# A change to a kernel

A Trainium2 kernel in raw Bass. Each change is traced through the code before it is run; then its result is given, and at the end why.

## The inputs

From the reference program:

~~~python
kernel_name = 'mk_xattn_ffn_d2_seqx_r4_fa2ed1'
~~~

The reference program's inputs, by name, type and shape:

~~~text
x: float32 [4, 1024, 256]
ctx_768: float32 [4, 77, 192]
mask_BxS2_bk0: bool [4, 77]
mask_BxS2_bf1: bool [4, 77]
L0_xattn_ln_x_g: float32 [192]
L0_xattn_ln_x_b: float32 [192]
L0_xattn_ln_l_g: float32 [256]
L0_xattn_ln_l_b: float32 [256]
L0_xattn_qn_g: float32 [64]
L0_xattn_kn_g: float32 [64]
L0_xattn_Wq: float32 [256, 256]
L0_xattn_Wkv: float32 [512, 192]
L0_xattn_Wlkv: float32 [512, 256]
L0_xattn_Wo: float32 [256, 256]
L0_xattn_bo: float32 [256]
L0_ffn_router_w: float32 [8, 256]
L0_ffn_w1: float32 [8, 1024, 256]
L0_ffn_b1: float32 [8, 1024]
L0_ffn_w2: float32 [8, 256, 1024]
L0_ffn_b2: float32 [8, 256]
L1_xattn_Wq: float32 [256, 256]
L1_xattn_Wk: float32 [192, 256]
L1_xattn_Wv: float32 [192, 256]
L1_xattn_Wo: float32 [256, 256]
L1_ffn_gate_w: float32 [256, 8]
L1_ffn_w1: float32 [8, 256, 512]
L1_ffn_w2: float32 [8, 256, 512]
L1_ffn_w3: float32 [8, 512, 256]
~~~

## The kernel

This version passes the check below. Parts that the changes do not touch are left out, as marked.

~~~python
from contextlib import ExitStack
import concourse.bass as bass
from concourse import mybir
F32 = mybir.dt.float32
F16 = mybir.dt.float16
I32 = mybir.dt.int32
U32 = mybir.dt.uint32
U8 = mybir.dt.uint8
ALU = mybir.AluOpType
ACT = mybir.ActivationFunctionType
AX = mybir.AxisListType
P = 128
B = 4
S = 1024
T = B * S // P
TB = S // P
D = 256
# ... lines 18 to 27 left out
E = 8
F0, F1 = 1024, 512
WS = 64.0
class Names:
    pass
class Mem:
    def __init__(self, nc, stack):
        self.nc, self.stack = nc, stack
    def sb(self, name, shape, dt=F32):
        return self.stack.enter_context(self.nc.sbuf_tensor(name, shape, dt))
    def ps(self, name, shape, dt=F32):
        return self.stack.enter_context(self.nc.psum_tensor(name, shape, dt))
    def sem(self, name):
        return self.stack.enter_context(self.nc.semaphore(name))
def setup(nc, mem, g, a):
    g.x = mem.sb("x_sb", [P, T, D])
    g.ident = mem.sb("ident", [P, P])
    g.ident16 = mem.sb("ident16", [P, P], F16)
    g.ones = mem.sb("ones", [P, P])
    g.neghalf = mem.sb("neghalf", [P, 64])
    g.ctxT = mem.sb("ctxT", [P, 2, B, MP])
    g.mean = mem.sb("mean", [P, T])
    g.rstd = mem.sb("rstd", [P, T])
    g.gain = mem.sb("gain", [P, HD0])
    g.shift = mem.sb("shift", [P, B + 1])
# ... lines 53 to 59 stand in the diff
def attention0_inputs(nc, g, a):
    with ExitStack() as st:
        m = Mem(nc, st)
        ctx = m.sb("ctx", [M, B, DC])
        zc = m.sb("zc", [M, B, DC])
        stats = m.sb("stats_c", [M, B, 6])
        mv = m.sb("mv_c", [M, B, 2])
# ... lines 67 to 76 left out
        khl = m.sb("khl_c", [M, B * H0, 3, HD0], F16)
        mask = m.sb("mask_c", [M, B], U8)
        gq = m.sb("gq_row", [P, HD0])
        gk = m.sb("gk_row", [P, HD0])
        gabs = m.sb("gabs", [P, 1])
        kv = m.ps("kv_c", [M, B, 2 * D])
        tr = m.ps("tr_c", [P, 4, 512])
        ld_ctx, ld_w, ld_g = m.sem("ld_ctx"), m.sem("ld_wkv"), m.sem("ld_g")
        v_step, p_step = m.sem("c_v_step"), m.sem("c_p_step")
# ... lines 86 to 97 stand in the diff
                             a["x"][i * S:(i + 1) * S, :].rearrange("(t p) d -> p t d", p=P)).then_inc(g.x_in, 16)
        @block.scalar
        def _(act):
            act.preload_act_table_set("natural_log_exp_and_others")
            act.dma_start(wkv[:, 0, :], a["WkvT"][0:P, :]).then_inc(ld_w, 16)
            act.dma_start(wkv[0:DC - P, 1, :], a["WkvT"][P:DC, :]).then_inc(ld_w, 16)
            for v, dst in ((a["ln_x_g"], gx), (a["ln_x_b"], bx)):
# ... lines 105 to 110 left out
            act.copy(g.ctxT[:, 0, :, 0:M], tr[:, 0, 0:B * M].rearrange("p (b m) -> p b m", b=B)).then_inc(ev, 1)
            act.copy(g.ctxT[0:DC - P, 1, :, 0:M],
# ... lines 113 to 115 left out
            act.activation(lnT[:, 0], tr[:, 2, 0:B * M].rearrange("p (b m) -> p b m", b=B), ACT.Identity,
                           bias=bx[:, 0:1], scale=gx[:, 0:1]).then_inc(ev, 1)
            act.activation(lnT[0:DC - P, 1], tr[0:DC - P, 3, 0:B * M].rearrange("p (b m) -> p b m", b=B),
                           ACT.Identity, bias=bx[0:DC - P, 1:2], scale=gx[0:DC - P, 1:2]).then_inc(ev, 1)
            act.wait_ge(kv_done, 1)
            act.activation(sq[:], kv[:, :, 0:D], ACT.Square).then_inc(sq_done, 1)
            act.copy(g.vctx[:], kv[:, :, D:2 * D]).then_inc(sq_done, 1)
            act.wait_ge(v_step, 16)
            act.copy(khl[:, :, 0:3:2, :], kn[:].rearrange("p (h o) d -> p h o d", o=1).to_broadcast([M, B * H0, 2, HD0])
                     ).then_inc(hi_done, 1)
            act.wait_ge(kt_done, 1)
            t16 = tr[:].bitcast(F16)
            for n in range(4):
                act.copy(g.kctx[:, n // 2, (n % 2) * 8:(n % 2) * 8 + 8, 0:M],
                         t16[:, n, 0:8 * MP].rearrange("p (h m) -> p h m", h=8)[:, :, 0:M]).then_inc(kt_ev, 1)
# ... lines 131 to 137 stand in the diff
            pool.memset(g.neghalf[:], -0.5).then_inc(g.consts, 1)
            pool.wait_ge(p_step, 2)
            for t in (g.ident, g.ident16):
                pool.affine_select(out=t[:], in_=t[:], compare_op=ALU.not_equal, fill=1.0, base=0,
                                   pattern=[[-1, P]], channel_multiplier=1).then_inc(g.consts, 1)
            pool.wait_ge(g.consts, 4)
            pool.wait_ge(v_step, 9)
            pool.tensor_tensor(rstd[:], ve[:], g.neghalf[0:M, 0:B], ALU.pow).then_inc(p_step, 1)
# ... lines 146 to 151 stand in the diff
            for b in range(B):
                dve.bn_stats(stats[:, b, :], ctx[:, b, :]).then_inc(v_step, 1)
            dve.wait_ge(v_step, 4)
            for b in range(B):
                dve.bn_aggr(mv[:, b, :], stats[:, b, :]).then_inc(v_step, 1)
            dve.wait_ge(v_step, 8)
            dve.tensor_scalar(ve[:], mv[:, :, 1], LN_EPS, None, ALU.add).then_inc(v_step, 1)
            dve.wait_ge(p_step, 3)
            for b in range(B):
                dve.tensor_scalar(zc[:, b, :], ctx[:, b, :], mv[:, b, 0:1], rstd[:, b:b + 1],
                                  ALU.subtract, ALU.mult).then_inc(v_step, 1)
            dve.wait_ge(sq_done, 1)
            dve.tensor_reduce(ss[:], sq[:].rearrange("p b (h d) -> p (b h) d", d=HD0), AX.X,
                              ALU.add).then_inc(v_step, 1)
            dve.wait_ge(v_step, 14)
            dve.tensor_scalar(ss[:], ss[:], 1.0 / HD0, RMS_EPS ** 2, ALU.mult, ALU.max).then_inc(v_step, 1)
            dve.wait_ge(p_step, 4)
            dve.wait_ge(sq_done, 2)
            dve.tensor_tensor(kn[:].rearrange("p (b h) d -> p b h d", b=B),
                              kv[:, :, 0:D].rearrange("p b (h d) -> p b h d", d=HD0),
                              rn[:].rearrange("p (b h o) -> p b h o", b=B, o=1).to_broadcast([M, B, H0, HD0]),
                              ALU.mult).then_inc(v_step, 1)
            dve.wait_ge(ld_g, 16 * 7)
            dve.scalar_tensor_tensor(g.gain[:], gq[:], SCALE0, gk[:], ALU.mult, ALU.mult).then_inc(v_step, 1)
# ... lines 176 to 178 left out
            dve.tensor_scalar(g.shift[:, B:B + 1], gabs[:], -float(HD0), None, ALU.mult).then_inc(v_step, 1)
            dve.tensor_scalar(g.shift[0:M, 0:B], mask[:], 1.0, -MASKED, ALU.subtract, ALU.mult).then_inc(v_step, 1)
            dve.wait_ge(v_step, 20)
            dve.tensor_scalar(g.shift[0:M, 0:B], g.shift[0:M, 0:B], g.shift[0:M, B:B + 1], None,
                              ALU.add).then_inc(v_step, 1)
            dve.wait_ge(hi_done, 1)
            dve.tensor_tensor(khl[:, :, 1, :], kn[:], khl[:, :, 0, :], ALU.subtract).then_inc(v_step, 1)
            dve.wait_ge(v_step, 22)
        @block.tensor
        def _(pe):
# ... lines 189 to 205 left out
            pe.wait_ge(hi_done, 1)
# ... lines 207 to 213 left out
def token_stats(nc, g, phase, eps_twice):
    with ExitStack() as st:
# ... lines 216 to 222 left out
        def _(dve):
            dve.wait_ge(g.x_in, 16 * B)
            with dve.Fori(0, T) as t:
                dve.bn_stats(stats[:, bass.ds(t, 1), :], g.x[:, bass.ds(t, 1), :]).then_inc(v_step, 1)
            dve.wait_ge(v_step, T)
            dve.tensor_tensor(tmp[:, 0, :], stats[:, :, 1], stats[:, :, 4], ALU.add).then_inc(v_step, 1)
            dve.tensor_tensor(tmp[:, 1, :], stats[:, :, 1], stats[:, :, 4], ALU.subtract).then_inc(v_step, 1)
            dve.tensor_tensor(tmp[:, 2, :], stats[:, :, 2], stats[:, :, 5], ALU.add).then_inc(v_step, 1)
            dve.wait_ge(v_step, T + 3)
            dve.tensor_scalar(g.mean[:], tmp[:, 0, :], 0.5, None, ALU.mult).then_inc(v_step, 1)
            dve.tensor_tensor(tmp[:, 3, :], tmp[:, 1, :], tmp[:, 1, :], ALU.mult).then_inc(v_step, 1)
            dve.wait_ge(v_step, T + 5)
            dve.scalar_tensor_tensor(tmp[:, 0, :], tmp[:, 3, :], D / 4, tmp[:, 2, :], ALU.mult, ALU.add).then_inc(v_step, 1)
            dve.wait_ge(v_step, T + 6)
            grow, eps = (1.0 + LN_EPS, LN_EPS ** 2) if eps_twice else (1.0, LN_EPS)
            dve.tensor_scalar(ve[:], tmp[:, 0, :], grow / D, eps, ALU.mult, ALU.add).then_inc(v_step, 1)
# ... lines 239 to 243 left out
def attention0(nc, g, a):
# ... lines 245 to 248 left out
    with ExitStack() as st:
# ... lines 250 to 260 left out
        hl = m.sb("hl0", [P, 2, 2 * H0, 3, HD0], F16)
# ... lines 262 to 280 left out
        py = hi[:, 1, :].rearrange("p (c d) -> p c d", c=2)
        ld = m.sem("l_ld")
        z_done, t1_done, e1_done, mm_done = m.sem("l_z"), m.sem("l_t1"), m.sem("l_e1"), m.sem("l_mm")
        sq_done, v_ev, ss_done, rn_done, qk_done = m.sem("l_sq"), m.sem("l_v"), m.sem("l_ss"), m.sem("l_rn"), m.sem("l_qk")
        hi_done, lo_done, t3_done, e3_act, e3_dve = m.sem("l_hi"), m.sem("l_lo"), m.sem("l_t3"), m.sem("l_e3a"), m.sem("l_e3v")
# ... lines 286 to 291 left out
        def _(sp):
            for k in range(2):
                sp.dma_start(w[:, k, :], a["WqkvT"][k * P:(k + 1) * P, :]).then_inc(ld, 16)
            sp.dma_start(gl[:], a["ln_l_g"].rearrange("(k p) -> p k", p=P), allow_slow_non_contiguous=True).then_inc(ld, 16)
            sp.dma_start(bl[:], a["ln_l_b"].rearrange("(k p) -> p k", p=P), allow_slow_non_contiguous=True).then_inc(ld, 16)
            sp.dma_start(bo[:], a["bo"].partition_broadcast(P)).then_inc(ld, 16)
            sp.dma_start(wo[:], a["WoT"].rearrange("(k p) n -> p k n", p=P)).then_inc(ld, 16)
# ... lines 299 to 302 left out
        def _(pe):
            pe.wait_ge(ld, LOADS)
# ... lines 305 to 321 left out
            def turn(t, i, later):
                pe.wait_ge(hi_done, t + 1)
                pe.wait_ge(lo_done, t + 1)
# ... lines 325 to 410 left out
        def _(act):
            act.wait_ge(ld, LOADS)
            def first(t, i, second):
# ... lines 414 to 416 left out
                for k in range(2):
                    last = act.activation(lnT[:, i, k, :], zT[i][:, k, :], ACT.Identity, bias=bl[:, k:k + 1],
                                          scale=gl[:, k:k + 1])
                last.then_inc(e1_done, 1)
            def norm(t0, l, i, second):
# ... lines 422 to 426 left out
                act.copy(v[:, bass.ds(l, 1), :], pv[i].rearrange("p (o d) -> p o d", o=1)).then_inc(v_ev, 1)
            def high(t, i, second):
                act.wait_ge(n_done, t + 1)
                if second:
                    act.wait_ge(t3_done, t - 1)
                act.copy(hl[:, i, :, 0:3:2, :],
                         qk[:, i].rearrange("p (h o) d -> p h o d", o=1).to_broadcast([P, 2 * H0, 2, HD0])).then_inc(hi_done, 1)
            def out(t0, l):
                t = t0 + l
                act.wait_ge(t3_done, t + 1)
                act.copy(kT[:, 1, :, bass.ds(l * P, P)], t3[:, 1, 0:H0, :]).then_inc(e3_act, 1)
            with act.Fori(0, B) as b:
# ... lines 439 to 453 left out
                for n in range(STEPS):
# ... lines 455 to 464 left out
                    bias = g.shift[:, B:B + 1] if k < TB else cshift[:]
                    act.activation(pr[0:r, n % 4], sc[0:r, n % 2], ACT.Exp, bias=bias).then_inc(e_done, 1)
        def sum_up(eng, sem, j, b, n):
# ... lines 468 to 470 left out
            eng.wait_ge(e_done, STEPS * b + n + 1)
            if k == 1:
                if u >= 2:
                    eng.wait_ge(den_done, UNITS * b + u - 1)
                eng.tensor_tensor(acc[:, u % 2, j, :], pr[:, (n - 1) % 4, j, :], pr[:, n % 4, j, :],
                                  ALU.add).then_inc(sem, 1)
            else:
                eng.wait_ge(sem, TB * (UNITS * b + u) + k - 1)
                r = rows(k)
                eng.tensor_tensor(acc[0:r, u % 2, j, :], acc[0:r, u % 2, j, :], pr[0:r, n % 4, j, :],
                                  ALU.add).then_inc(sem, 1)
        @block.gpsimd
        def _(pool):
            pool.wait_ge(ld, LOADS)
            def root(t, i):
# ... lines 486 to 489 left out
                pool.tensor_tensor(xt, xt, bo[:], ALU.add).then_inc(bo_done, 1)
            with pool.Fori(0, B) as b:
                pool.wait_ge(mm_done, b * TB + 1)
                pool.tensor_copy(cshift[:], g.shift[0:M, bass.ds(b, 1)]).then_inc(vc_done, 1)
                pool.tensor_copy(v[0:M, TB, :], g.vctx[:, bass.ds(b, 1), :].rearrange("p o d -> p (o d)")).then_inc(vc_done, 1)
# ... lines 495 to 500 left out
        def _(dve):
            def center(t, i, second):
                if second:
                    dve.wait_ge(t1_done, t - 1)
                dve.tensor_scalar(z[:, i:i + 1, :], g.x[:, bass.ds(t, 1), :], g.mean[:, bass.ds(t, 1)],
                                  g.rstd[:, bass.ds(t, 1)], ALU.subtract, ALU.mult).then_inc(z_done, 1)
            def norm(t, i, second):
                dve.wait_ge(sq_done, t + 1)
                dve.tensor_reduce(ss[:, i, :], sq[:, i, :].rearrange("p (h d) -> p h d", d=HD0), AX.X,
                                  ALU.add).then_inc(ss_done, 1)
                dve.wait_ge(ss_done, 2 * t + 1)
                dve.tensor_scalar(ss[:, i, :], ss[:, i, :], 1.0 / HD0, RMS_EPS ** 2, ALU.mult, ALU.max).then_inc(ss_done, 1)
                dve.wait_ge(rn_done, t + 1)
                if second:
                    dve.wait_ge(hi_done, t - 1)
                dve.tensor_tensor(qk[:, i], pqk[i].rearrange("p (h d) -> p h d", d=HD0),
                                  rn[:, i, :].rearrange("p (h o) -> p h o", o=1).to_broadcast([P, 2 * H0, HD0]),
                                  ALU.mult).then_inc(qk_done, 1)
                dve.wait_ge(qk_done, t + 1)
                dve.tensor_tensor(qk[:, i, 0:H0, :], qk[:, i, 0:H0, :],
                                  g.gain[:].rearrange("p (o d) -> p o d", o=1).to_broadcast([P, H0, HD0]),
                                  ALU.mult).then_inc(n_done, 1)
                dve.wait_ge(hi_done, t + 1)
                dve.tensor_tensor(hl[:, i, :, 1, :], qk[:, i], hl[:, i, :, 0, :], ALU.subtract).then_inc(lo_done, 1)
            def out(t0, l):
# ... lines 526 to 528 left out
                dve.tensor_copy(kT[:, 0, :, bass.ds(l * P, P)], t3[:, 0, H0:, :]).then_inc(e3_dve, 1)
            def normalise(b, u):
# ... lines 531 to 535 left out
                dve.tensor_tensor(oT[:, pair, :], po[u % 2], rden[:], ALU.mult).then_inc(o_done, 1)
            def residual(b, half):
                for r in range(2):
# ... lines 539 to 541 left out
                    dve.tensor_tensor(xt, xt, py, ALU.add).then_inc(x_done, 1)
            with dve.Fori(0, B) as b:
# ... lines 544 to 547 left out
                with dve.Fori(1, TB // 2) as n:
# ... lines 549 to 561 left out
                    if u > 0 and k == 2:
                        normalise(b, u - 1)
                    if u == 2 and k == 7:
                        residual(b, 0)
                normalise(b, UNITS - 1)
                residual(b, 1)
            dve.wait_ge(x_done, UNITS * B)
# ... lines 569 to 577 stand in the diff
        n_max = max(dst.shape[3] for dst, _ in parts)
        stage = m.sb(g.name("stage"), [P, 4, n_max])
        ld = [m.sem(g.name(f"w_ld{i}")) for i in range(4)]
        hi_done, lo_done = m.sem(g.name("w_hi")), m.sem(g.name("w_lo"))
        block = st.enter_context(nc.Block())
        work = [(dst, src, e) for dst, src in parts for e in range(E)]
        @block.sync
        def _(sp):
            for i, (dst, src, e) in enumerate(work):
                if i >= 4:
                    sp.wait_ge(lo_done, i - 3)
                v = src(e)
                sp.dma_start(stage[:, i % 4, 0:dst.shape[3]].rearrange("p (k n) -> p k n", k=v.shape[1]),
                             v).then_inc(ld[i % 4], 16)
        @block.scalar
        def _(act):
            for i, (dst, src, e) in enumerate(work):
                act.wait_ge(ld[i % 4], 16 * (i // 4 + 1))
                act.mul(dst[:, 0, e, :], stage[:, i % 4, 0:dst.shape[3]], WS).then_inc(hi_done, 1)
        @block.vector
        def _(dve):
            for i, (dst, src, e) in enumerate(work):
                dve.wait_ge(hi_done, i + 1)
                dve.scalar_tensor_tensor(dst[:, 1, e, :], stage[:, i % 4, 0:dst.shape[3]], WS, dst[:, 0, e, :],
                                         ALU.mult, ALU.subtract).then_inc(lo_done, 1)
            dve.wait_ge(lo_done, len(work))
def route(nc, g, a, gate):
    with ExitStack() as st:
        m = Mem(nc, st)
        nm = g.name
        z = m.sb(nm("z"), [P, 2, D])
        zhl = m.sb(nm("zhl"), [P, T, 2 * D], F16)
        zTs = m.sb(nm("zTs"), [P, 2, 2, P])
# ... lines 611 to 614 left out
        lg, l2, oh0, oh1, wk, wk2, ex = (m.sb(nm(f"r{i}"), [P, T, E]) for i in range(7))
        m0, m1, r0, e1, sm, den, pf = (m.sb(nm(f"c{i}"), [P, T]) for i in range(7))
        cnt, cumt, base = (m.sb(nm(f"e{i}"), [P, E]) for i in range(3))
        cnti, cntj = (m.sb(nm(f"ei{i}"), [P, E], I32) for i in range(2))
        tef = m.sb(nm("tef"), [1, NT])
        pz = [m.ps(nm(f"pz{i}"), [P, 4, P]) for i in range(2)]
# ... lines 621 to 623 left out
        ld, z_done, hi_done, lo_done = m.sem(nm("ld")), m.sem(nm("z_")), m.sem(nm("hi")), m.sem(nm("lo"))
# ... lines 625 to 628 left out
        def _(sp):
            sp.dma_start(gw[:], gate.rearrange("(k p) e -> p k e", p=P)).then_inc(ld, 16)
        @block.gpsimd
        def _(pool):
# ... lines 633 to 639 left out
            pool.wait_ge(lo_done, T)
            pool.wait_ge(g.cleared, 16)
# ... lines 642 to 647 left out
        def _(pe):
            pe.wait_ge(ld, 16)
# ... lines 650 to 675 left out
            pe.matmul(ptot[:, 0:T * E], g.ones[:], sel, start=True, stop=True).then_inc(rk_done, 1)
        @block.scalar
        def _(act):
            def high(t, i, second):
                act.wait_ge(z_done, t + 1)
                act.copy(zhl[:, bass.ds(t, 1), 0:D], z[:, i:i + 1, :]).then_inc(hi_done, 1)
                act.wait_ge(t_done, t + 1)
                if second:
                    act.wait_ge(lg_done, t - 1)
                act.copy(zTs[:, i], pz[i][:, 0:2, :]).then_inc(ev, 1)
# ... lines 686 to 691 left out
            act.activation(ex[:], l2[:], ACT.Exp).then_inc(ex_done, 1)
# ... lines 693 to 698 left out
        def _(dve):
            def center(t, i, second):
                if second:
                    dve.wait_ge(t_done, t - 1)
                    dve.wait_ge(hi_done, t - 1)
                    dve.wait_ge(lo_done, t - 1)
                dve.tensor_scalar(z[:, i:i + 1, :], g.x[:, bass.ds(t, 1), :], g.mean[:, bass.ds(t, 1)],
                                  g.rstd[:, bass.ds(t, 1)], ALU.subtract, ALU.mult).then_inc(z_done, 1)
            def low(t, i):
                dve.wait_ge(hi_done, t + 1)
                dve.tensor_tensor(zhl[:, bass.ds(t, 1), D:], z[:, i:i + 1, :], zhl[:, bass.ds(t, 1), 0:D],
                                  ALU.subtract).then_inc(lo_done, 1)
# ... lines 711 to 720 left out
            def step(ins):
                n[0] += 1
                ins.then_inc(v_step, 1)
                dve.wait_ge(v_step, n[0])
# ... lines 725 to 727 left out
            for src, top, oh in ((lg, m0, oh0), (l2, m1, oh1)):
                step(dve.tensor_reduce(top[:], src[:], AX.X, ALU.max))
                step(dve.tensor_tensor(wk[:], src[:], over_e(top[:]), ALU.is_equal))
                step(dve.tensor_tensor(wk2[:], wk[:], over_t(rev[:]), ALU.mult))
                step(dve.tensor_reduce(r0[:], wk2[:], AX.X, ALU.max))
                step(dve.tensor_tensor(oh[:], over_t(rev[:]), over_e(r0[:]), ALU.is_equal))
                if src is lg:
                    step(dve.scalar_tensor_tensor(l2[:].rearrange("p t e -> p (t e)"), oh0[:].rearrange("p t e -> p (t e)"),
                                                  MASKED, lg[:].rearrange("p t e -> p (t e)"), ALU.mult, ALU.add))
            step(dve.tensor_tensor(wk[:], oh0[:], oh1[:], ALU.add))
            assert n[0] == CHOSEN
            step(dve.tensor_tensor(l2[:], lg[:], over_e(m0[:]), ALU.subtract))
            step(dve.tensor_tensor(sm[:], m1[:], m0[:], ALU.subtract))
            assert n[0] == SHIFTED
            dve.wait_ge(ex_done, 2)
            step(dve.tensor_reduce(den[:], ex[:], AX.X, ALU.add))
            step(dve.tensor_scalar(den[:], den[:], 1e-9, 1.0, ALU.mult, ALU.add))
            step(dve.tensor_tensor(den[:], den[:], e1[:], ALU.add))
            step(dve.reciprocal(g.wt[:, 0, :], den[:]))
            step(dve.tensor_tensor(g.wt[:, 1, :], g.wt[:, 0, :], e1[:], ALU.mult))
            dve.wait_ge(rk_done, 1)
            tot = ptot[:, 0:T * E].rearrange("p (t e) -> p t e", e=E)
            step(dve.tensor_copy(ex[:], tot))
            step(dve.tensor_scalar(wk2[:], ex[:], 0.0, 1.0, ALU.mult, ALU.add))
            for e in range(E):
                last = dve.tensor_tensor_scan(l2[:, :, e], wk2[:, :, e], ex[:, :, e], 0.0, ALU.mult, ALU.add)
# ... lines 754 to 765 stand in the diff
            for oh, pos in zip((oh0, oh1), g.pos):
                step(dve.tensor_tensor(wk2[:], oh[:], l2[:], ALU.mult))
                step(dve.tensor_reduce(pf[:], wk2[:], AX.X, ALU.add))
                step(dve.tensor_copy(pos[:], pf[:]))
            step(dve.tensor_tensor(tiles[:], tiles[:], over_t(cumt[0:1, :], NT, 1), ALU.is_ge))
            step(dve.tensor_reduce(tef[:], tiles[:], AX.X, ALU.add))
            step(dve.tensor_scalar(tef[:], tef[:], float(E - 1), None, ALU.min))
            step(dve.tensor_copy(g.expert[:], tef[:]))
            assert n[0] == ROUTED, n[0]
CHOSEN = 13
SHIFTED = 15
ROUTED = 49
def experts(nc, g, a, layer):
# ... lines 779 to 800 stand in the diff
        up_done, act_done, g_done = m.sem(nm("up")), m.sem(nm("act")), m.sem(nm("gd"))
# ... lines 802 to 833 stand in the diff
        def _(pe):
            def turn(i, s, half, early):
# ... lines 836 to 918 stand in the diff
            if layer == 0:
                dve.wait_ge(bld, 32)
# ... lines 921 to 971 stand in the diff
        nm = g.name
        R = 4
        rows = m.sb(nm("rows"), [P, R, 2, D])
        got = [m.sem(nm(f"got{i}")) for i in range(R)]
        added = m.sem(nm("added"))
        block = st.enter_context(nc.Block())
        @block.gpsimd
        def _(pool):
            for t in range(T):
                if t >= R:
                    pool.wait_ge(added, 2 * (t - R) + 2)
                for k in range(2):
                    pool.indirect_dma_start(rows[:, t % R, k, :], None, g.ys,
                                            bass.IndirectOffsetOnAxis(ap=g.pos[k][:, t:t + 1], axis=0)
                                            ).then_inc(got[t % R], 16)
        @block.vector
        def _(dve):
            for t in range(T):
                dve.wait_ge(got[t % R], 32 * (t // R + 1))
                for k in range(2):
                    if k:
                        dve.wait_ge(added, 2 * t + 1)
                    dve.scalar_tensor_tensor(g.x[:, t, :], rows[:, t % R, k, :], g.wt[:, k, t:t + 1], g.x[:, t, :],
                                             ALU.mult, ALU.add).then_inc(added, 1)
            dve.wait_ge(added, 2 * T)
def attention1_context(nc, g, a, at):
    with ExitStack() as st:
# ... lines 999 to 1008 left out
        ld, pool_done, mm_done, v_step, v_ev = m.sem("k_ld"), m.sem("k_pool"), m.sem("k_mm"), m.sem("k_v"), m.sem("k_vev")
# ... lines 1010 to 1012 left out
        def _(sp):
            for w, src in ((wk, a["Wk1"]), (wv, a["Wv1"])):
                sp.dma_start(w[:, 0, :], src[0:P, :]).then_inc(ld, 16)
                sp.dma_start(w[0:DC - P, 1, :], src[P:DC, :]).then_inc(ld, 16)
            sp.dma_start(mask8[:], a["mask1"].partition_broadcast(P)).then_inc(ld, 16)
            sp.dma_start(at.wq[:], a["Wq1"].rearrange("(k p) n -> p k n", p=P)).then_inc(ld, 16)
            sp.wait_ge(pool_done, 2)
            for h in range(H1):
                r = 32 * (h % 4)
                sp.dma_start(at.wo[r:r + HD1, h // 4, :], a["Wo1"][h * HD1:(h + 1) * HD1, :]).then_inc(wo_ld, 16)
            sp.wait_ge(wo_ld, 16 * H1)
# ... lines 1024 to 1033 left out
        def _(pe):
            pe.wait_ge(ld, 16 * 6)
# ... lines 1036 to 1045 left out
        def _(act):
            act.wait_ge(mm_done, 1)
            act.wait_ge(pool_done, 1)
            for b in range(B):
                act.copy(at.v[:, b, :, 0:HD1], pv[:, b, 0:D].rearrange("p (h d) -> p h d", d=HD1)).then_inc(v_ev, 1)
            act.wait_ge(v_ev, B)
        @block.vector
        def _(dve):
            dve.wait_ge(ld, 16 * 6)
            dve.tensor_copy(mask[:], mask8[:]).then_inc(v_step, 1)
            dve.wait_ge(v_step, 1)
            dve.tensor_scalar(at.bias[:], mask[:], 1.0, -MASKED, ALU.subtract, ALU.mult).then_inc(v_step, 1)
            dve.wait_ge(mm_done, 1)
            for hg in range(2):
                dve.scalar_tensor_tensor(kT[:, hg].rearrange("p b m -> p (b m)"), pk[:, hg, 0:B * M], SCALE1,
                                         mask[:].rearrange("p b m -> p (b m)"), ALU.mult, ALU.mult).then_inc(v_step, 1)
            dve.wait_ge(v_step, 4)
            dve.wait_ge(pool_done, 4)
            for b in range(B):
                for hg in range(2):
                    dve.tensor_tensor(at.k[:, b, hg], kT[:, hg, b:b + 1, :].to_broadcast([P, 8, M]),
                                      own[:].rearrange("p (j o) -> p j o", o=1).to_broadcast([P, 8, M]),
                                      ALU.mult).then_inc(kbd_done, 1)
            dve.wait_ge(kbd_done, 2 * B)
def attention1(nc, g, a, at):
    LAG = 3
    SLOT = 4
    C = 4
    with ExitStack() as st:
# ... lines 1075 to 1090 left out
        s_done, add_done, max_done, sub_done, e_done = (m.sem("b_" + n) for n in ("s", "add", "max", "sub", "e"))
# ... lines 1092 to 1095 left out
        def steps(eng, body):
            head = LAG + 1
            for c in range(head):
                body(0, 0, c, lambda x: 0 <= x)
            with eng.Fori(0, B - 1) as n:
                for r in range(TB):
                    body(n * TB, n, head + r, lambda x: True)
            last = (B - 1) * TB
            for c in range(head, TB + LAG + 1):
                body(last, B - 1, c, lambda x: x < TB)
        @block.tensor
        def _(pe):
            def body(base, b0, c, live):
# ... lines 1109 to 1156 left out
                if live(d):
                    pe.wait_ge(o_ev, base + d + 1)
# ... lines 1159 to 1163 left out
        def _(act):
            def body(base, b0, c, live):
                if live(c):
                    t = base + c
                    act.wait_ge(t_done, t + 1)
                    act.copy(zT[:], front[:, 0:2, :]).then_inc(zT_ev, 1)
                d = c - LAG
                if live(d):
                    t = base + d
                    for n in range(4):
                        act.wait_ge(pt_done, 4 * t + n + 1)
                        act.copy(pT[:, d % 2, 4 * n:4 * n + 4, :], pt[:, n % 2]).then_inc(pt_ev, 1)
                if live(c):
                    t = base + c
                    act.wait_ge(q_done, t + 1)
                    act.copy(qT[:], front[:, 2:4, :]).then_inc(q_ev, 1)
                if live(c - 1):
                    t = base + c - 1
                    act.wait_ge(sub_done, t + 1)
                    act.activation(s[:, (c - 1) % SLOT], s[:, (c - 1) % SLOT], ACT.Exp).then_inc(e_done, 1)
                if live(d):
                    act.wait_ge(o_done, base + d + 1)
                    act.copy(oT[:].rearrange("p n t -> p (n t)"), back[:]).then_inc(o_ev, 1)
# ... lines 1187 to 1190 left out
        def _(pool):
            def body(base, b0, c, live):
                d = c - LAG
                if live(d) and d % TB == 0:
                    b = b0 + d // TB
                    if d > 0:
                        pool.wait_ge(o_done, base + d)
                    pool.tensor_copy(v[:].rearrange("p (o h) d -> p o h d", o=1), at.v[:, bass.ds(b, 1)]
                                     ).then_inc(v_done, 1)
                if live(c - 2):
                    i = (c - 2) % SLOT
                    pool.wait_ge(r_done, base + c - 1)
                    pool.tensor_tensor(s[:, i], s[:, i], per_key(rs[:, i, :]), ALU.mult).then_inc(n_done, 1)
                if live(c - 1):
                    i = (c - 1) % SLOT
                    pool.wait_ge(max_done, base + c)
                    pool.tensor_tensor(s[:, i], s[:, i], per_key(mx[:, i, :]), ALU.subtract).then_inc(sub_done, 1)
            steps(pool, body)
        @block.vector
        def _(dve):
# ... lines 1211 to 1216 left out
            def body(base, b0, c, live):
                if c == 0:
                    center(base, 0)
                if live(c - 2):
                    i, t = (c - 2) % SLOT, base + c - 2
                    dve.wait_ge(e_done, t + 1)
                    dve.tensor_reduce(sm[:, i, :], s[:, i], AX.X, ALU.add).then_inc(sum_done, 1)
                    dve.wait_ge(sum_done, t + 1)
                    dve.reciprocal(rs[:, i, :], sm[:, i, :]).then_inc(r_done, 1)
                if live(c - 1):
                    i, t = (c - 1) % SLOT, base + c - 1
                    if c - 1 >= SLOT:
                        dve.wait_ge(pt_done, 4 * (t - SLOT) + 4)
                    dve.wait_ge(s_done, t + 1)
                    dve.tensor_tensor(s[:, i].rearrange("p (n j) m -> p n j m", n=C),
                                      psc[:, :, 0:4 * M].rearrange("p n (j m) -> p n j m", m=M),
                                      at.bias[:, bass.ds(b0 + (c - 1) // TB, 1), :].rearrange("p (n o) m -> p n o m", n=1)
                                      .to_broadcast([P, C, 4, M]), ALU.add).then_inc(add_done, 1)
                    dve.wait_ge(add_done, t + 1)
                    dve.tensor_reduce(mx[:, i, :], s[:, i], AX.X, ALU.max).then_inc(max_done, 1)
                if live(c + 1):
                    center(base, c + 1)
                d = c - LAG
                if live(d):
                    t = base + d
                    dve.wait_ge(y_done, t + 1)
                    xt = g.x[:, bass.ds(t, 1), :]
                    dve.tensor_tensor(xt, xt, back[:, 0:D].rearrange("p (o d) -> p o d", o=1), ALU.add).then_inc(x_done, 1)
# ... lines 1245 to 1268 left out
def program(nc, a, out, start=0, stages=4):
# ... lines 1270 to 1272 left out
    g.zs = nc.dram_tensor("sorted_tokens", [SLOTS, 2 * D], F16, kind="Internal").ap()
    g.ys = nc.dram_tensor("sorted_results", [SLOTS, D], F32, kind="Internal").ap()
    with ExitStack() as whole:
        mem = Mem(nc, whole)
# ... lines 1277 to 1343 left out
~~~

## The check

Each version is built for the chip and then run in the instruction-level simulator with its race detector on. The run must end, and the outputs must be finite and agree with the reference within bounds. A version can fail by a data race, a semaphore race, a deadlock, NaN or inf, wrong values, a read of memory that it has not written, or a refusal by the build. The simulator fills memory that was never written with NaN and refuses most reads of bytes that still belong to an earlier tile.

## Change 1, to the kernel above

~~~diff
--- before.py
+++ after.py
@@ -53,7 +53,6 @@
     g.pos = [mem.sb(f"pos{k}", [P, T], U32) for k in range(2)]
     g.wt = mem.sb("wt", [P, 2, T])
     g.expert = mem.sb("expert", [1, NT], I32)
-    g.zeros = mem.sb("zeros", [P, 2 * D], F16)
     g.cleared = mem.sem("cleared")
     g.x_in = mem.sem("x_in")
     g.consts = mem.sem("consts")
@@ -86,12 +85,13 @@
         t_done, ev, kv_done, sq_done = m.sem("c_t_done"), m.sem("c_ev"), m.sem("c_kv"), m.sem("c_sq")
         hi_done, kt_done, kt_ev = m.sem("c_hi"), m.sem("c_ktd"), m.sem("c_ktev")
         z_zero = m.sem("z_zero")
+        zeros = m.sb("zeros", [P, 2 * D], F16)
         block = st.enter_context(nc.Block())
         @block.sync
         def _(sp):
             sp.wait_ge(z_zero, 1)
             sp.dma_start(g.zs.rearrange("(n p) d -> p n d", p=P),
-                         g.zeros[:].rearrange("p (o d) -> p o d", o=1).to_broadcast([P, NT, 2 * D])).then_inc(g.cleared, 16)
+                         zeros[:].rearrange("p (o d) -> p o d", o=1).to_broadcast([P, C * NT, 2 * D])).then_inc(g.cleared, 16)
             sp.dma_start(ctx[:], a["ctx"].rearrange("b m d -> m b d")).then_inc(ld_ctx, 16)
             for i in range(B):
                 sp.dma_start(g.x[:, i * TB:(i + 1) * TB, :],
@@ -131,7 +131,7 @@
             act.wait_ge(kt_ev, 4)
         @block.gpsimd
         def _(pool):
-            pool.memset(g.zeros[:], 0.0).then_inc(z_zero, 1)
+            pool.memset(zeros[:], 0.0).then_inc(z_zero, 1)
             pool.memset(g.ident[:], 0.0).then_inc(p_step, 1)
             pool.memset(g.ident16[:], 0.0).then_inc(p_step, 1)
             pool.memset(g.ones[:], 1.0).then_inc(g.consts, 1)
@@ -146,6 +146,7 @@
             pool.wait_ge(v_step, 15)
             pool.tensor_tensor(rn[:], ss[:], g.neghalf[0:M, 0:B * H0], ALU.pow).then_inc(p_step, 1)
             pool.wait_ge(p_step, 4)
+            pool.wait_ge(g.cleared, 16)
         @block.vector
         def _(dve):
             dve.wait_ge(ld_ctx, 16)
@@ -569,9 +570,10 @@
 def hold(eng, g, sem, value):
     eng.wait_ge(sem, value)
     eng.wait_ge(g.consts, 4)
-NT = (2 * B * S + E * (P - 1)) // P + 1
+C = 2
+NT = (2 * B * S + E * (C * P - 1)) // (C * P)
 NT += NT % 2
-SLOTS = NT * P
+SLOTS = NT * C * P
 def load_experts(nc, g, parts):
     with ExitStack() as st:
         m = Mem(nc, st)
@@ -754,12 +756,12 @@
                 n[0] += 1
                 last.then_inc(v_step, 1)
             dve.wait_ge(v_step, n[0])
-            step(dve.tensor_scalar(cnti[:], l2[:, T - 1, :], float(P - 1), None, ALU.add))
-            step(dve.tensor_scalar(cntj[:], cnti[:], P.bit_length() - 1, None, ALU.logical_shift_right))
+            step(dve.tensor_scalar(cnti[:], l2[:, T - 1, :], float(C * P - 1), None, ALU.add))
+            step(dve.tensor_scalar(cntj[:], cnti[:], (C * P).bit_length() - 1, None, ALU.logical_shift_right))
             step(dve.tensor_copy(cnt[:], cntj[:]))
             step(dve.tensor_tensor_scan(cumt[:], wk2[:, 0, :], cnt[:], 0.0, ALU.mult, ALU.add))
             step(dve.tensor_tensor(base[:], cumt[:], cnt[:], ALU.subtract))
-            step(dve.tensor_scalar(base[:], base[:], float(P), None, ALU.mult))
+            step(dve.tensor_scalar(base[:], base[:], float(C * P), None, ALU.mult))
             step(dve.tensor_tensor(l2[:], l2[:], ex[:], ALU.subtract))
             step(dve.tensor_tensor(l2[:], l2[:], prk[:, 0:T * E].rearrange("p (t e) -> p t e", e=E), ALU.add))
             step(dve.tensor_tensor(l2[:], l2[:], over_t(base[:]), ALU.add))
@@ -779,22 +781,24 @@
     F = F0 if layer == 0 else F1
     NF = F // P
     NU = 8
+    Q = 4
+    HQ = NF // 2
     with ExitStack() as st:
         m = Mem(nc, st)
         nm = g.name
-        zt = m.sb(nm("zt"), [P, 2, 2 * D], F16)
-        zTs = m.sb(nm("zTt"), [P, 2, 4, P], F16)
-        h32 = m.sb(nm("h32"), [P, 2, NF, P])
-        gt = m.sb(nm("g32"), [P, 2, NF, P]) if layer else None
-        hh = m.sb(nm("hh"), [P, 2, NF, P], F16)
-        hl = m.sb(nm("hl"), [P, 2, NF, P], F16)
-        ysb = m.sb(nm("ysb"), [P, 2, D])
+        zt = m.sb(nm("zt"), [P, 2, C, 2 * D], F16)
+        zTs = m.sb(nm("zTt"), [P, 2, 4, C * P], F16)
+        h32 = m.sb(nm("h32"), [P, 2, 2, C * P])
+        gt = m.sb(nm("g32"), [P, 2, 2, C * P]) if layer else None
+        hh = m.sb(nm("hh"), [P, 2, NF, C * P], F16)
+        hl = m.sb(nm("hl"), [P, 2, NF, C * P], F16)
+        ysb = m.sb(nm("ysb"), [P, 2, C, D])
         if layer == 0:
             b1 = m.sb(nm("b1"), [P, E, NF])
             b2 = m.sb(nm("b2"), [P, E, D])
-        pz = [m.ps(nm(f"pzt{i}"), [P, 8, P], F16) for i in range(2)]
-        ph = m.ps(nm("ph"), [P, 2, NU, P])
-        py = [m.ps(nm(f"pyt{i}"), [P, 512]) for i in range(2)]
+        pz = [m.ps(nm(f"pzt{i}"), [P, 4, C * P], F16) for i in range(2)]
+        ph = m.ps(nm("ph"), [P, Q, 2, C * P])
+        py = [m.ps(nm(f"pyt{i}"), [P, 2, D]) for i in range(C)]
         ld = [m.sem(nm(f"zld{i}")) for i in range(2)]
         sto = [m.sem(nm(f"yst{i}")) for i in range(2)]
         bld, t_done, zev = m.sem(nm("bld")), m.sem(nm("tt")), m.sem(nm("zev"))
@@ -802,32 +806,30 @@
         hi_done, lo_done, dn_done, yev = m.sem(nm("hid")), m.sem(nm("lod")), m.sem(nm("dn")), m.sem(nm("yev"))
         block = st.enter_context(nc.Block())
         up_w, down_w = g.up_w, g.down_w
-        def steps(eng, body):
-            body(0, 0, 0)
-            body(1, 1, 1)
-            with eng.Fori(1, NT // 2) as n:
-                body(2 * n, 0, 2)
-                body(2 * n + 1, 1, 2)
+        def expert_of(eng, i):
+            return eng.value_load(g.expert[0:1, bass.ds(i, 1)], min_val=0, max_val=E - 1)
         @block.sync
         def _(sp):
             if layer == 0:
                 sp.dma_start(b1[:], a["b1"].rearrange("e (f p) -> p e f", p=P), allow_slow_non_contiguous=True
                              ).then_inc(bld, 16)
                 sp.dma_start(b2[:], a["b2"].partition_broadcast(P)).then_inc(bld, 16)
+            zs = g.zs.rearrange("(i c p) d -> p i c d", p=P, c=C)
+            ys = g.ys.rearrange("(i c p) d -> p i c d", p=P, c=C)
             def load(i, s, early):
                 if not early:
                     sp.wait_ge(t_done, i - 1)
-                sp.dma_start(zt[:, s, :], g.zs[bass.ds(i * P, P), :]).then_inc(ld[s], 16)
+                sp.dma_start(zt[:, s:s + 1], zs[:, bass.ds(i, 1)]).then_inc(ld[s], 16)
             for i in range(4):
                 load(i, i % 2, i < 2)
             with sp.Fori(2, NT // 2) as n:
                 for s in range(2):
                     load(2 * n + s, s, False)
-                    sp.wait_ge(yev, 2 * n + s - 3)
-                    sp.dma_start(g.ys[bass.ds((2 * n + s - 4) * P, P), :], ysb[:, s, :]).then_inc(sto[s], 16)
+                    sp.wait_ge(yev, C * (2 * n + s - 3))
+                    sp.dma_start(ys[:, bass.ds(2 * n + s - 4, 1)], ysb[:, s:s + 1]).then_inc(sto[s], 16)
             for i in range(NT - 4, NT):
-                sp.wait_ge(yev, i + 1)
-                sp.dma_start(g.ys[i * P:(i + 1) * P, :], ysb[:, i % 2, :]).then_inc(sto[i % 2], 16)
+                sp.wait_ge(yev, C * (i + 1))
+                sp.dma_start(ys[:, i], ysb[:, i % 2]).then_inc(sto[i % 2], 16)
             for i in range(2):
                 sp.wait_ge(sto[i], 16 * (NT // 2))
         @block.tensor
@@ -836,83 +838,103 @@
                 pe.wait_ge(ld[s], 16 * half + 16)
                 if not early:
                     pe.wait_ge(zev, i - 1)
-                for k in range(4):
-                    last = pe.transpose(pz[s][:, k, :], zt[:, s, k * P:(k + 1) * P], g.ident16[:])
+                for c in range(C):
+                    for k in range(4):
+                        last = pe.transpose(pz[s][:, k, c * P:(c + 1) * P], zt[:, s, c, k * P:(k + 1) * P], g.ident16[:])
                 last.then_inc(t_done, 1)
-            def up(i, s, early):
-                e = pe.value_load(g.expert[0:1, bass.ds(i, 1)], min_val=0, max_val=E - 1)
-                if not early:
-                    pe.wait_ge(act_done, i - 1)
-                    if layer:
-                        pe.wait_ge(g_done, i - 1)
+            def up(i, s, e, early):
                 hold(pe, g, zev, i + 1)
-                for f in range(NU):
+                for q in range(Q):
+                    if not early:
+                        if layer == 0:
+                            hold(pe, g, act_done, Q * i - Q + q + 1)
+                        else:
+                            hold(pe, g, act_done if q < HQ else g_done, HQ * i - HQ + q % HQ + 1)
+                    for f in range(2):
+                        n = 0
+                        for k in range(2):
+                            for wp, zp in ((0, 0), (0, 1), (1, 0)):
+                                last = pe.matmul(ph[:, q, f, :], up_w(wp, e, k, 2 * q + f), zTs[:, s, 2 * zp + k, :],
+                                                 start=(n == 0), stop=(n == 5))
+                                n += 1
+                    last.then_inc(up_done, 1)
+            def down(i, s, e, early):
+                pe.wait_ge(hi_done, HQ * i + HQ)
+                hold(pe, g, lo_done, HQ * i + HQ)
+                for c in range(C):
+                    if not early:
+                        hold(pe, g, yev, C * i - C + c + 1)
                     n = 0
-                    for k in range(2):
-                        for wp, zp in ((0, 0), (0, 1), (1, 0)):
-                            last = pe.matmul(ph[:, s, f, :], up_w(wp, e, k, f), zTs[:, s, 2 * zp + k, :],
-                                             start=(n == 0), stop=(n == 5))
+                    for f in range(NF):
+                        for wp, hp in ((0, hh), (0, hl), (1, hh)):
+                            last = pe.matmul(py[c][:, 0, :], hp[:, s, f, c * P:(c + 1) * P], down_w(wp, e, f),
+                                             start=(n == 0), stop=(n == 3 * NF - 1))
                             n += 1
-                last.then_inc(up_done, 1)
-            def down(i, s, early):
-                e = pe.value_load(g.expert[0:1, bass.ds(i, 1)], min_val=0, max_val=E - 1)
-                if not early:
-                    pe.wait_ge(yev, i - 1)
-                pe.wait_ge(hi_done, i + 1)
-                hold(pe, g, lo_done, i + 1)
-                n = 0
-                for f in range(NF):
-                    for wp, hp in ((0, hh), (1, hh), (0, hl)):
-                        last = pe.matmul(py[s][:, 0:D], hp[:, s, f, :], down_w(wp, e, f),
-                                         start=(n == 0), stop=(n == 3 * NF - 1))
-                        n += 1
-                last.then_inc(dn_done, 1)
+                    last.then_inc(dn_done, 1)
             if layer == 0:
                 pe.wait_ge(bld, 32)
+            e = [expert_of(pe, i) for i in range(3)]
             turn(0, 0, 0, True)
             turn(1, 1, 0, True)
-            up(0, 0, True)
-            up(1, 1, True)
+            up(0, 0, e[0], True)
+            up(1, 1, e[1], False)
             turn(2, 0, 1, False)
-            down(0, 0, True)
-            up(2, 0, False)
+            down(0, 0, e[0], True)
+            up(2, 0, e[2], False)
             turn(3, 1, 1, False)
-            down(1, 1, True)
+            down(1, 1, e[1], False)
             with pe.Fori(1, NT // 2 - 1) as n:
+                e = [expert_of(pe, 2 * n + i) for i in range(3)]
                 for s in range(2):
                     i = 2 * n + s
-                    up(i + 1, 1 - s, False)
+                    up(i + 1, 1 - s, e[s + 1], False)
                     turn(i + 2, s, n + 1, False)
-                    down(i, s, False)
-            up(NT - 1, 1, False)
-            down(NT - 2, 0, False)
-            down(NT - 1, 1, False)
+                    down(i, s, e[s], False)
+            e = [expert_of(pe, NT - 2 + i) for i in range(2)]
+            up(NT - 1, 1, e[1], False)
+            down(NT - 2, 0, e[0], False)
+            down(NT - 1, 1, e[1], False)
+        def steps(eng, body):
+            body(0, 0, True)
+            body(1, 1, True)
+            with eng.Fori(1, NT // 2) as n:
+                body(2 * n, 0, False)
+                body(2 * n + 1, 1, False)
         @block.scalar
         def _(act):
             if layer == 0:
                 act.wait_ge(bld, 32)
-                def body(i, s, early):
-                    if early == 2:
-                        act.wait_ge(lo_done, i - 1)
-                        act.wait_ge(dn_done, i - 1)
-                    e = act.value_load(g.expert[0:1, bass.ds(i, 1)], min_val=0, max_val=E - 1)
-                    hold(act, g, up_done, i + 1)
-                    for f in range(NF):
-                        last = act.activation(h32[:, s, f, :], ph[:, s, f, :], ACT.Relu,
-                                              bias=b1[:, bass.ds(e, 1), f], scale=1.0 / WS)
+            def body(i, s, early):
+                if layer == 0:
+                    e = expert_of(act, i)
+                def units(q):
+                    if not (early and s == 0 and q < 2):
+                        if layer == 0:
+                            act.wait_ge(lo_done, HQ * i + q - 1)
+                        else:
+                            act.wait_ge(g_done, HQ * i + q - 1)
+                    hold(act, g, up_done, Q * i + q + 1)
+                    if layer == 0:
+                        for f in range(2):
+                            last = act.activation(h32[:, q % 2, f, :], ph[:, q, f, :], ACT.Relu,
+                                                  bias=b1[:, bass.ds(e, 1), 2 * q + f], scale=1.0 / WS)
+                    else:
+                        last = act.activation(h32[:, q], ph[:, q], ACT.Silu, scale=1.0 / WS)
                     last.then_inc(act_done, 1)
-                    act.wait_ge(act_done, i + 1)
-                    act.copy(hh[:, s], h32[:, s]).then_inc(hi_done, 1)
-            else:
-                def body(i, s, early):
-                    if early == 2:
-                        act.wait_ge(g_done, i - 1)
-                    act.wait_ge(up_done, i + 1)
-                    act.activation(h32[:, s], ph[:, s, 0:NF, :], ACT.Silu, scale=1.0 / WS).then_inc(act_done, 1)
-                    if early == 2:
-                        act.wait_ge(dn_done, i - 1)
-                    act.wait_ge(g_done, i + 1)
-                    act.copy(hh[:, s], gt[:, s]).then_inc(hi_done, 1)
+                def high(q):
+                    if layer == 0:
+                        act.wait_ge(act_done, HQ * i + q + 1)
+                    else:
+                        act.wait_ge(g_done, HQ * i + q + 1)
+                    if not early and q == 0:
+                        act.wait_ge(dn_done, C * i - C)
+                    src = gt if layer else h32
+                    act.copy(hh[:, s, 2 * q:2 * q + 2, :], src[:, q % 2]).then_inc(hi_done, 1)
+                units(0)
+                for q in range(1, HQ):
+                    units(q)
+                    high(q - 1)
+                high(HQ - 1)
             steps(act, body)
         @block.vector
         def _(dve):
@@ -921,51 +943,58 @@
             def evacuate(i, s, early):
                 dve.wait_ge(t_done, i + 1)
                 if not early:
-                    dve.wait_ge(up_done, i - 1)
-                dve.tensor_copy(zTs[:, s], pz[s][:, 0:4, :]).then_inc(zev, 1)
+                    dve.wait_ge(up_done, Q * i - Q)
+                dve.tensor_copy(zTs[:, s], pz[s][:]).then_inc(zev, 1)
             def hidden(i, s, early):
                 if layer:
-                    dve.wait_ge(act_done, i + 1)
-                    if not early:
-                        dve.wait_ge(lo_done, i - 1)
-                    dve.scalar_tensor_tensor(gt[:, s].rearrange("p f t -> p (f t)"),
-                                             ph[:, s, NF:, :].rearrange("p f t -> p (f t)"), 1.0 / WS,
-                                             h32[:, s].rearrange("p f t -> p (f t)"), ALU.mult, ALU.mult
-                                             ).then_inc(g_done, 1)
+                    for q in range(HQ):
+                        if not (early and s == 0):
+                            dve.wait_ge(lo_done, HQ * i + q - 1)
+                        dve.wait_ge(act_done, HQ * i + q + 1)
+                        dve.wait_ge(up_done, Q * i + HQ + q + 1)
+                        dve.scalar_tensor_tensor(gt[:, q].rearrange("p f t -> p (f t)"),
+                                                 ph[:, HQ + q].rearrange("p f t -> p (f t)"), 1.0 / WS,
+                                                 h32[:, q].rearrange("p f t -> p (f t)"), ALU.mult, ALU.mult
+                                                 ).then_inc(g_done, 1)
                 if not early:
-                    dve.wait_ge(dn_done, i - 1)
-                dve.wait_ge(hi_done, i + 1)
-                dve.tensor_tensor(hl[:, s], gt[:, s] if layer else h32[:, s], hh[:, s], ALU.subtract
-                                  ).then_inc(lo_done, 1)
+                    dve.wait_ge(dn_done, C * i - C)
+                src = gt if layer else h32
+                for q in range(HQ):
+                    dve.wait_ge(hi_done, HQ * i + q + 1)
+                    dve.tensor_tensor(hl[:, s, 2 * q:2 * q + 2, :], src[:, q % 2], hh[:, s, 2 * q:2 * q + 2, :],
+                                      ALU.subtract).then_inc(lo_done, 1)
             def result(i, s, half, early):
-                dve.wait_ge(dn_done, i + 1)
+                if layer == 0:
+                    e = expert_of(dve, i)
                 if not early:
                     dve.wait_ge(sto[s], 16 * half)
-                if layer == 0:
-                    e = dve.value_load(g.expert[0:1, bass.ds(i, 1)], min_val=0, max_val=E - 1)
-                    dve.scalar_tensor_tensor(ysb[:, s:s + 1, :], py[s][:, 0:D].rearrange("p (o d) -> p o d", o=1),
-                                             1.0 / WS, b2[:, bass.ds(e, 1), :], ALU.mult, ALU.add).then_inc(yev, 1)
-                else:
-                    dve.tensor_scalar(ysb[:, s, :], py[s][:, 0:D], 1.0 / WS, None, ALU.mult).then_inc(yev, 1)
+                for c in range(C):
+                    if layer == 0:
+                        hold(dve, g, dn_done, C * i + c + 1)
+                        dve.scalar_tensor_tensor(ysb[:, s, c:c + 1, :], py[c][:, 0:1, :], 1.0 / WS,
+                                                 b2[:, bass.ds(e, 1), :], ALU.mult, ALU.add).then_inc(yev, 1)
+                    else:
+                        dve.wait_ge(dn_done, C * i + c + 1)
+                        dve.tensor_scalar(ysb[:, s, c, :], py[c][:, 0, :], 1.0 / WS, None, ALU.mult).then_inc(yev, 1)
             evacuate(0, 0, True)
             evacuate(1, 1, True)
             hidden(0, 0, True)
+            hidden(1, 1, True)
             evacuate(2, 0, False)
             result(0, 0, 0, True)
-            hidden(1, 1, True)
+            hidden(2, 0, False)
             evacuate(3, 1, False)
             result(1, 1, 0, True)
             with dve.Fori(1, NT // 2 - 1) as n:
                 for s in range(2):
                     i = 2 * n + s
-                    hidden(i, s, False)
+                    hidden(i + 1, 1 - s, False)
                     evacuate(i + 2, s, False)
                     result(i, s, n, False)
-            hidden(NT - 2, 0, False)
+            hidden(NT - 1, 1, False)
             result(NT - 2, 0, NT // 2 - 1, False)
-            hidden(NT - 1, 1, False)
             result(NT - 1, 1, NT // 2 - 1, False)
-            dve.wait_ge(yev, NT)
+            dve.wait_ge(yev, C * NT)
 def combine(nc, g):
     with ExitStack() as st:
         m = Mem(nc, st)
~~~

### Trace

**Step 1. Inventory, in diff order.**
- `setup`: `g.zeros` removed (512 F16, 1024 bytes per partition).
- `attention0_inputs`: local `zeros`; broadcast count becomes `C * NT`; the memset targets `zeros`; gpsimd ends on `pool.wait_ge(g.cleared, 16)`.
- Constants: `C = 2`, new `NT`, `SLOTS`.
- `route`: count rounding, shift amount and base scale use `C * P`.
- `experts` allocations: `zt`, `zTs`, `h32`, `gt`, `hh`, `hl`, `ysb`; PSUM `pz`, `ph`, `py`.
- `experts` sync: 256-slot loads and stores.
- `experts` PE: `turn`, `up` by q, `down` by c, expert registers loaded ahead.
- `experts` ACT: `units` and `high`, one pair of feature blocks at a time.
- `experts` DVE: `evacuate`, `hidden`, `result`, with `hidden` one tile earlier.

**Step 2. Moved zeros.** Who writes them before the DMA? `pool.memset(zeros[:], 0.0).then_inc(z_zero, 1)`, and sync has `sp.wait_ge(z_zero, 1)`. The destination is [128, SLOTS/128, 512], the source [128, 80, 512]. Does the buffer outlive the read? The full increment of 16 means all data landed, and gpsimd waits for that before its block ends. The DMA is the first sync work after a memset that waits for nothing, so no cycle forms.

**Step 3. Counts.** B*S = 4096, so 8192 + 8*255 = 10232, and 10232 // 256 = 39, rounded up to NT = 40. The sum of ceilings over eight experts is at most 39, so the tiles suffice. SLOTS = 10240 = 80*128, which agrees with `C * NT`. The shift is `(256).bit_length() - 1` = 8, which divides by 256 after adding 255. `base` is multiplied by 256. The number of `step` calls is unchanged, so ROUTED = 49 holds. `attention1` has its own local `C = 4`, which does not leak out. The uses of NT in left-out lines cannot be seen.

**Step 4. PSUM.** `pz`: 4*256*2 = 2048 bytes, two banks. `ph`: 2*256*4 = 2048 bytes per q, four banks. `py`: 2048 bytes each, two banks. That is exactly eight, with each q and each c in a bank of its own. Bank q holds two groups, f = 0 and f = 1; can the second start damage the first? The Trainium skill states that the first matmul of a group clears bits over the bank but not data. Group f = 0 has finished its six matmuls by then, so its sums stay. Each matmul has 256 output columns.

**Step 5. SBUF, layer 0.** zt 4096, zTs 4096, h32 4096, hh 8192, hl 8192, ysb 4096, b1 256, b2 8192: 41216 bytes, against 30976 before. If the weights are high and low F16 for eight experts, they take 131072. x takes 32768. The other names in `setup` come to about 2740 plus 32*MP for `ctxT`. The sum is about 207800 + 32*MP. The context code places `8 * MP` F16 values in a 1024-wide row, so MP is at most 128, giving at most about 211,900 against about 208 KiB (about 212,800). It fits with at least about 900 bytes, if nothing else is live. The lines of `program` that settle this are left out.

**Step 6. Sync loads and stores.** The view `(i c p) d -> p i c d` puts slot 256i + 128c + p at partition p, which matches `zt[:, s, c, ...]` and `py[c]`. Loads 0..3 come first. In the loop n = 2: load 4 waits t_done 3, and turn 2 was the last reader of slot 0. Then `yev` >= 2 precedes store 0. At n = 19: loads 38 and 39, stores 34 and 35. The tail stores 36..39 at yev 74, 76, 78, 80. The final waits are 320 each, from 20 stores per slot.

**Step 7. PE against ACT, layer 0.** `up(1)` is not early, so q waits act_done >= q + 1, tile 0's read of bank q. `up(2)` waits 5 + q, tile 1's. ACT tile 0: `units(2)` waits lo_done 1, which needs `high(0)`; that is issued after `units(1)` and before `units(2)`, so DVE can proceed. Tile 1, q = 0 waits lo_done 3: unit 4 uses slot 0, whose last user was unit 2, the third increment. In general unit g waits g - 1, which covers unit g - 2; HQ is even, so the parity carries over tiles. `high` at tile 2 waits dn_done 2, both halves of down 0, before overwriting `hh[:, 0]`.

**Step 8. DVE order: does the earlier `hidden` make a cycle?** Start: evacuate 0 and 1, hidden 0 and 1, evacuate 2, result 0, hidden 2, evacuate 3, result 1. PE: up 0, up 1, turn 2, down 0, up 2, turn 3, down 1. hidden 1 needs up 1 only. hidden 2 needs dn_done 2 and up 2, which needs zev 3, from evacuate 2, already issued. evacuate 3 needs turn 3, which follows up 2. down 1 waits yev 1 and 2, from result 0.
Middle, n = 1: up 3 needs zev 4; turn 4 needs load 4; down 2 needs lo_done 12 and yev 3 and 4 from result 1. hidden 3 needs dn_done 4, down 1. result 2 waits sto[0] >= 16, store 0. Every edge points backwards.
Last: the loop ends at n = 18, with up 38 by `e[2]`, turn 39, down 37; the tail runs up 39, down 38, down 39. DVE hidden 38 is in the loop and hidden 39 in the tail. `result(NT - 2)` waits 16*19, and stores 0..36 of slot 0 number 19.

**Step 9. Reuse of the remaining buffers.** `zTs[:, s]` is overwritten after up_done >= 4i - 4, the end of up(i-2). `pz[s]` waits zev >= i - 1. `hl` waits dn_done >= 2i - 2, the end of down(i-2). Each `py[c]` waits yev >= 2i - 2 + c + 1, the previous read of that bank. DVE may read py[0] while PE writes py[1]; the banks differ, so no collision follows.

**Step 10. Layer 1.** NF = 4, HQ = 2. Banks 0 and 1 are read by Silu, 2 and 3 by the DVE product. PE waits act_done >= 2i - 2 + q + 1 for the first pair and the same count of g_done for the second. `gt[:, q]` waits lo_done >= 2i + q - 1, the previous tile's unit q, and each lo follows the hi that read it. `h32[:, q]` waits g_done of the same count. The product reads only one tensor from PSUM, which the Trainium skill requires of a Vector instruction. Both products precede the hi waits, while ACT runs both units before `high(0)`, so no cycle appears.

**Step 11. Operands and registers.** `b1[:, bass.ds(e, 1), 2 * q + f]` is [128, 1]. `py[c][:, 0:1, :]`, the `ysb` slice and the `b2` slice are all [128, 1, 256]. In layer 1 `e` is undefined in ACT's `body`, but only the layer 0 branch names it. Three expert registers are live on PE at once, a moderate demand.

**Step 12. Weighing.** No fault was found. The riskiest new access is the two-slot `h32` ring in layer 0, overwritten by ACT while DVE still subtracts from it; `act.wait_ge(lo_done, HQ * i + q - 1)` closes it. What remains is SBUF space, which fits under the bound found but rests partly on unseen lines. The forecast is a pass.

Verdict before the run: it passes the check (chance of passing: 85 in 100).

### Result

The version passed the check.

## Why change 1 passed

A near version failed with a data race:

~~~text
PsumBankConflict: PSUM bank conflict (core 0): DVE READ(e0_pyt0) and the earlier PE WRITE(e0_pyt0) both use PSUM bank 6, partitions 0-31, and nothing orders them: the earlier instruction is PE instruction #1890 and engine DVE is only synchronized with PE instructions through #1866.
Prior Instruction I-3518 :  PE Matmult out=[dt.float32@e0_pyt0_set+256:[[512, 128], [1, 256]]] in=[dt.float16@weights_b_set:R[PE_tmp_3492][[32768, 128], [1, 256]], dt.float16@e0_hh_set+1920:[[4096, 128], [1, 128]]] start_tensor_calc=False stop_tensor_calc=True tile_size=(128, 128) tile_position=(0, 0)  update:S[e0_dn]++1
[cut]
~~~

From that version to this one:

~~~diff
--- before.py
+++ after.py
@@ -799,5 +799,5 @@
         pz = [m.ps(nm(f"pzt{i}"), [P, 4, C * P], F16) for i in range(2)]
         ph = m.ps(nm("ph"), [P, Q, 2, C * P])
-        py = [m.ps(nm(f"pyt{i}"), [P, C, D]) for i in range(2)]
+        py = [m.ps(nm(f"pyt{i}"), [P, 2, D]) for i in range(C)]
         ld = [m.sem(nm(f"zld{i}")) for i in range(2)]
         sto = [m.sem(nm(f"yst{i}")) for i in range(2)]
@@ -860,13 +860,13 @@
                     last.then_inc(up_done, 1)
             def down(i, s, e, early):
-                if not early:
-                    pe.wait_ge(yev, C * i - C)
                 pe.wait_ge(hi_done, HQ * i + HQ)
                 hold(pe, g, lo_done, HQ * i + HQ)
                 for c in range(C):
+                    if not early:
+                        hold(pe, g, yev, C * i - C + c + 1)
                     n = 0
                     for f in range(NF):
                         for wp, hp in ((0, hh), (0, hl), (1, hh)):
-                            last = pe.matmul(py[s][:, c, :], hp[:, s, f, c * P:(c + 1) * P], down_w(wp, e, f),
+                            last = pe.matmul(py[c][:, 0, :], hp[:, s, f, c * P:(c + 1) * P], down_w(wp, e, f),
                                              start=(n == 0), stop=(n == 3 * NF - 1))
                             n += 1
@@ -883,5 +883,5 @@
             up(2, 0, e[2], False)
             turn(3, 1, 1, False)
-            down(1, 1, e[1], True)
+            down(1, 1, e[1], False)
             with pe.Fori(1, NT // 2 - 1) as n:
                 e = [expert_of(pe, 2 * n + i) for i in range(3)]
@@ -972,9 +972,9 @@
                     if layer == 0:
                         hold(dve, g, dn_done, C * i + c + 1)
-                        dve.scalar_tensor_tensor(ysb[:, s, c:c + 1, :], py[s][:, c:c + 1, :], 1.0 / WS,
+                        dve.scalar_tensor_tensor(ysb[:, s, c:c + 1, :], py[c][:, 0:1, :], 1.0 / WS,
                                                  b2[:, bass.ds(e, 1), :], ALU.mult, ALU.add).then_inc(yev, 1)
                     else:
                         dve.wait_ge(dn_done, C * i + c + 1)
-                        dve.tensor_scalar(ysb[:, s, c, :], py[s][:, c, :], 1.0 / WS, None, ALU.mult).then_inc(yev, 1)
+                        dve.tensor_scalar(ysb[:, s, c, :], py[c][:, 0, :], 1.0 / WS, None, ALU.mult).then_inc(yev, 1)
             evacuate(0, 0, True)
             evacuate(1, 1, True)
~~~

The place most open to failure is the PE/DVE overlap in the down projection. PE writes the half c = 1 while DVE is still evacuating c = 0. `py = [m.ps(nm(f"pyt{i}"), [P, 2, D]) for i in range(C)]` makes each tensor 2*256*4 = 2048 bytes, so each half has a bank of its own. `hold(pe, g, yev, C * i - C + c + 1)` then holds PE until DVE has read that half of the previous tile.

The near version used `py[s][:, c, :]` with shape `[P, C, D]`, so both halves of a tile shared one bank. The message shows this. The prior matmul writes `e0_pyt0_set+256`, the c = 1 half, in bank 6, and DVE is synchronized with PE only through #1866. Since 1890 - 1866 = 24 = 3 * NF with NF = 8, #1866 is likely the last c = 0 matmul, the one `hold(dve, g, dn_done, C * i + c + 1)` waits for. The columns were disjoint, but the bank was not.

The rule stands in the message and in a skill page. The PSUM page says that two engines must be kept apart by bank and quadrant, not by address. Consecutive tiles now share a bank, so `down(1, 1, e[1], False)` must wait too. On the chip: not run.

The trace in hindsight. The forecast was right. Step 9 decided it: "DVE may read py[0] while PE writes py[1]; the banks differ". Together with its yev count it covers the hazard of the near version, although step 12 named the `h32` ring as the riskiest access instead.

One step is false. Step 8 says "hidden 1 needs up 1 only"; in fact it waits on `hi_done` 5 to 8 in layer 0, and ACT behind those waits on `lo_done` from 3 upward. No cycle follows: `lo_done` 3 and 4 come from hidden 0, which is issued earlier, and 5 and 6 come from hidden 1's own first two units, which wait only for `hi_done` 5 and 6.

Step 5 rested on left-out lines for the space total, as step 3 did for unseen uses of NT; step 11's register count was a guess. The pass settles that this version builds and fits.

To carry over. When a PSUM result is split into parts so that one engine evacuates the first while PE writes the next, check that the parts lie in different banks, since disjoint columns of one bank still conflict. If consecutive tiles then share those banks, check that each part's first write, from the second tile on, waits for the previous read of that bank.
